# A change to a kernel

A Trainium2 kernel in raw Bass. Each change is traced through the code before it is run; then its result is given, and at the end why.

## The inputs

From the reference program:

~~~python
kernel_name = 'mk_lm_tower_d1_tok_ids2048_r4_d24526'
~~~

The reference program's inputs, by name, type and shape:

~~~text
x: int32 [16, 256]
L0_tok_emb: float32 [12500, 75]
L0_tok_W: float32 [75, 512]
L0_tok_b: float32 [512]
L0_attn_Wq: float32 [512, 512]
L0_attn_Wk: float32 [512, 128]
L0_attn_Wv: float32 [512, 128]
L0_attn_Wo: float32 [512, 512]
L0_ffn_A: float32 [64, 16, 512]
L0_ffn_B: float32 [64, 512, 16]
L0_ffn_W: float32 [512, 512]
L0_ffn_bias: float32 [512]
~~~

## The kernel

This version passes the check below. Parts that the changes do not touch are left out, as marked.

~~~python
from contextlib import ExitStack
import concourse.bass as bass
from concourse import mybir
F32 = mybir.dt.float32
F32R = mybir.dt.float32r
BF16 = mybir.dt.bfloat16
I32 = mybir.dt.int32
U32 = mybir.dt.uint32
ALU = mybir.AluOpType
ACT = mybir.ActivationFunctionType
AX = mybir.AxisListType
P = 128
HEADS = 16
KV = 4
# ... lines 15 to 19 left out
def tower_kernel(nc, ids, emb, w_tok, b_tok, w_q, w_k, w_v, w_o, a_t, b_t, w_t, bias, out):
    EMB = emb.shape[1]
    EA = EMB + 1
    D = w_tok.shape[1]
    DC = D // P
    NT = ids.shape[1]
    TT = 2
    S = TT * P
    NB = NT // TT
    HD = D // HEADS
    KD = KV * HD
    QKV = D + 2 * KD
    AR = a_t.shape[1]
    NA = AR // 16
    R = AR // NA
    RC = AR // P
    ROOT = float(D) ** 0.5
    QSCALE = float(HD) ** -0.5
# ... lines 38 to 40 left out
    with ExitStack() as ctx:
        def sb(name, shape, dt=F32):
            return ctx.enter_context(nc.sbuf_tensor(name, shape, dt))
        def psum(name, shape, dt=F32):
# ... lines 45 to 48 left out
        ps_small = psum("ps_small", [P, 512])
        ps_vec = psum("ps_vec", [P, 3, 512])
# ... lines 51 to 62 left out
        stage = shared_a[:, :].rearrange("p (i n) -> p i n", i=2)
        squares = shared_a[:, 0:AR]
        routed = squares
        u = shared_a[:, AR:2 * AR]
        result = shared_a[:, 4 * D:6 * D].rearrange("p (t n) -> p t n", t=TT)
        x = shared_a[:, 6 * D:8 * D].rearrange("p (t n) -> p t n", t=TT)
        shared_b = sb("shared_b", [P, 6 * D])
        w_qkv = shared_b[:, :].rearrange("p (c n) -> p c n", c=DC)
        h0 = shared_b[:, 0:TT * D].rearrange("p (t n) -> p t n", t=TT)
        h1 = shared_b[:, TT * D:2 * TT * D].rearrange("p (t n) -> p t n", t=TT)
        h0_next = shared_b[:, 2 * TT * D:3 * TT * D].rearrange("p (t n) -> p t n", t=TT)
        prob0 = sb("prob0", [P, 2, GROUP, S])
        prob1 = sb("prob1", [P, 2, GROUP, P])
        w_emb = prob1[:, 0, :, :].rearrange("p g s -> p (g s)")
        wc = prob0[:, 0, :, :].rearrange("p g s -> p (g s)")[:, 0:D]
        wc_t = prob0[:, 1, :, :].rearrange("p g s -> p (g s)")[:, 0:D].rearrange("p (c n) -> p c n", c=DC)
        w_mean = sb("w_mean", [P, 2])
        we_h = sb("we_h", [P, D], F32R)
        we_l = sb("we_l", [P, D], F32R)
        m_h = sb("m_h", [P, QKV], F32R)
        m_l = sb("m_l", [P, QKV], F32R)
        wo_h = sb("wo_h", [P, DC * D], F32R)
        wo_l = sb("wo_l", [P, DC * D], F32R)
        at_h = sb("at_h", [P, DC * AR], F32R)
        at_l = sb("at_l", [P, DC * AR], F32R)
        wt_h = sb("wt_h", [P, DC * D], F32R)
        wt_l = sb("wt_l", [P, DC * D], F32R)
        bt_h = sb("bt_h", [P, RC * D], F32R)
        bt_l = sb("bt_l", [P, RC * D], F32R)
        e_tok = sb("e_tok", [P, TT, EA])
        e_scaled = sb("e_scaled", [P, TT, EA])
        et_h = sb("et_h", [P, S], F32R)
        et_l = sb("et_l", [P, S], F32R)
        e2_h = sb("e2_h", [P, S], F32R)
# ... lines 97 to 101 left out
        q_h = sb("q_h", [P, TT, KV, P], F32R)
        q_l = sb("q_l", [P, TT, KV, P], F32R)
        k_h = sb("k_h", [P, S], F32R)
        k_l = sb("k_l", [P, S], F32R)
        q_stack = sb("q_stack", [P, TT, GROUP, KV, P], F32R)
        k_stack = sb("k_stack", [P, KV, S], F32R)
        v_tok = sb("v_tok", [P, TT, KD])
        row_max = sb("row_max", [P, TT, HEADS])
        m_rows_h = sb("m_rows_h", [TT * HEADS, P], F32R)
        m_rows_l = sb("m_rows_l", [TT * HEADS, P], F32R)
        rden = sb("rden", [P, S])
        o_t = sb("o_t", [P, 2, S])
        ot_h, ot_l = (q[:, :, :, :].rearrange("p t c q -> p (t c q)").rearrange("p (c s) -> p c s", c=KV) for q in (q_h, q_l))
        stats2 = sb("stats2", [P, TT, 6])
        mean_var2 = sb("mean_var2", [P, TT, 2])
        var_eps2 = sb("var_eps2", [P, TT])
        rstd2 = sb("rstd2", [P, TT])
        xt_h = sb("xt_h", [P, TT, DC, P], F32R)
        xt_l = sb("xt_l", [P, TT, DC, P], F32R)
        arrows = sb("arrows", [P, NA + TOPK])
        top8 = sb("top8", [P, 8])
        struck = sb("struck", [P, NA + TOPK])
        route = sb("route", [P, NA])
        v_sum = sb("v_sum", [P, R])
        ut_h = sb("ut_h", [P, RC, P], F32R)
        ut_l = sb("ut_l", [P, RC, P], F32R)
        passed = sem("passed")
        const_pool = sem("const_pool")
        const_dve = sem("const_dve")
        idx_in = sem("idx_in")
        small_in = sem("small_in")
        qkv_in = sem("qkv_in")
        bias_in = sem("bias_in")
        big_in = [sem("big_in0"), sem("big_in1")]
        set_dve = sem("set_dve")
        set_act = sem("set_act")
        set_pe = sem("set_pe")
        part_hi = sem("part_hi")
        part_lo = sem("part_lo")
# ... lines 141 to 144 left out
        etl_ready = sem("etl_ready")
        h0_done = sem("h0_done")
        h0_ready = sem("h0_ready")
# ... lines 148 to 164 left out
        stacked = [sem(f"stacked{j}") for j in range(KV)]
# ... lines 166 to 168 left out
        mh_ready = sem("mh_ready")
# ... lines 170 to 176 left out
        oth_ready = sem("oth_ready")
        otl_ready = sem("otl_ready")
# ... lines 179 to 198 left out
        utl_ready = sem("utl_ready")
# ... lines 200 to 202 left out
        def after(eng, s, b, per, k):
            n = b * per + k
            if isinstance(n, int) and n <= 0:
                return
            eng.wait_ge(s, n)
# ... lines 208 to 213 left out
        heads = [(g, c) for j in range(KV) for g in range(j + 1) for c in range(j + 1) if j in (g, c)]
        pieces = []
        for weight, hi, lo, n in ((w_o, wo_h, wo_l, 1), (a_t, at_h, at_l, 2), (w_t, wt_h, wt_l, 1), (b_t, bt_h, bt_l, 2)):
            src = weight.rearrange("(c p) n -> p c n", p=P)
            c = src.shape[1] // n
            for i in range(n):
                w = 4 * D
                pieces.append((src[:, i * c:(i + 1) * c, :], hi[:, i * w:(i + 1) * w], lo[:, i * w:(i + 1) * w]))
        block = ctx.enter_context(nc.Block())
        @block.sync
        def _(sp):
            sp.dma_start(idx_all[:, 0:NT], ids).then_inc(idx_in, 16)
            sp.dma_start(w_emb[0:EMB, :], w_tok).then_inc(small_in, 16)
            sp.dma_start(w_emb[EMB:EA, :], b_tok.rearrange("(o n) -> o n", o=1)).then_inc(small_in, 16)
            sp.dma_start(w_qkv[:, :, 0:D], w_q.rearrange("(c p) n -> p c n", p=P)).then_inc(qkv_in, 16)
            sp.dma_start(w_qkv[:, :, D:D + KD], w_k.rearrange("(c p) n -> p c n", p=P)).then_inc(qkv_in, 16)
            sp.dma_start(w_qkv[:, :, D + KD:QKV], w_v.rearrange("(c p) n -> p c n", p=P)).then_inc(qkv_in, 16)
            sp.dma_start(bias_rows[:, :], bias.rearrange("(o n) -> o n", o=1).broadcast_to([P, D])).then_inc(bias_in, 16)
            def load_piece(i):
                if i >= 2:
                    sp.wait_ge(part_lo, i - 1)
                src = pieces[i][0]
                dst = stage[:, i % 2, :].rearrange("p (c n) -> p c n", n=src.shape[2])
                sp.dma_start(dst, src).then_inc(big_in[i % 2], 16)
            load_piece(0)
            load_piece(1)
            def stack(b, j):
                if j == 0:
                    after_apart(sp, st_done, b - 1, 3 * KV, 3 * KV)
                    after_apart(sp, kl_ready, b, 1, 1)
                    after_apart(sp, ql_ready, b, 2, 2)
                rows = slice(HD * j, HD * (j + 1))
                for slot, part in enumerate((k_h, k_l, k_h)):
                    sp.dma_start(k_stack[HD * slot:HD * (slot + 1), j, :].bitcast(F32),
# ... lines 248 to 251 left out
            def stack_max(b):
                after_apart(sp, ml_ready, b, 1, 1)
                for slot, part in enumerate((m_rows_h, m_rows_l)):
                    row = q_stack[QSTACK + slot:QSTACK + slot + 1, :, :, :, :]
                    sp.dma_start(row.rearrange("o t g c q -> o (t g c) q").bitcast(F32),
                                 part[:, :].bitcast(F32)).then_inc(m_stacked, 16)
            def store(f, t):
                after_apart(sp, result_ready, f, TT, t + 1)
                sp.dma_start(out[bass.ds(f * S + t * P, P), :], result[:, t, :]).then_inc(stored[t], 16)
            def iteration(b, f, n):
                if f is not None:
                    store(f, 0)
                if b is not None:
                    stack_max(b)
                if n is not None:
                    stack(n, 0)
                if f is not None:
                    store(f, 1)
# ... lines 270 to 278 stand in the diff
            with sp.Fori(2, NB - 1) as b:
                iteration(b, b - 1, b + 1)
            iteration(NB - 1, NB - 2, None)
            iteration(None, NB - 1, None)
            for t in range(TT):
                sp.wait_ge(stored[t], 16 * NB)
        @block.gpsimd
        def _(pool):
# ... lines 287 to 290 left out
            nc.gpsimd.memset(e_tok[:, :, EMB:EA], 1.0).then_inc(const_pool, 1)
# ... lines 292 to 312 left out
            def rstd_attn(b):
                after_apart(pool, mv_ready, b, TT, TT)
# ... lines 315 to 324 stand in the diff
                after(pool, eps2_ready, b, TT, t + 1)
                nc.gpsimd.tensor_tensor(rstd2[:, t:t + 1], var_eps2[:, t:t + 1], minus_half[:, 0:1],
# ... lines 327 to 337 left out
            def iteration(b, f, n):
                if f is not None:
                    spread(f, 0)
                    spread(f, 1)
                if n is not None:
# ... lines 343 to 359 stand in the diff
                iteration(b, b - 1, b + 1)
            iteration(NB - 1, NB - 2, None)
            iteration(None, NB - 1, None)
            pool.wait_ge(gathered, (NB + 1) * 16 * TT)
        @block.scalar
        def _(act):
            def e_hi(b):
                after(act, et_done, b, 1, 1)
                nc.scalar.copy(et_h[0:EA, :], ps_small[0:EA, 0:S]).then_inc(eth_ready, 1)
            def h0_out(b):
                after(act, h0_moved, b, TT, 0)
                for t in range(TT):
                    after(act, h0_done, b, TT, t + 1)
                    nc.scalar.mul(h0_next[:, t, :], ps_vec[:, 0, :], ROOT).then_inc(h0_ready, 1)
            def h0_move(b):
                after(act, h0_ready, b, TT, TT)
                for t in range(TT):
                    after(act, h1_ready, b - 1, TT, t + 1)
                    nc.scalar.copy(h0[:, t, :], h0_next[:, t, :]).then_inc(h0_moved, 1)
            def e2_hi(b):
                after(act, e2t_done, b, 1, 1)
                nc.scalar.copy(e2_h[0:EA, :], ps_turn[0:EA, 0:S]).then_inc(e2h_ready, 1)
            def qkv_hi(b):
                for j in range(KV):
                    after(act, stacked[j], b - 1, n_stack, n_stack)
                after(act, k_done, b, 1, 1)
                nc.scalar.copy(k_h[:, :], ps_small[:, 0:S]).then_inc(kh_ready, 1)
                after(act, wo_done, b - 1, TT, TT)
                for i in range(2):
                    after(act, q_done, b, 2, i + 1)
                    nc.scalar.copy(q_h[:, :, 2 * i:2 * i + 2, :].rearrange("p t c q -> p c t q"),
                                   ps_vec[:, i, :].rearrange("p (c t q) -> p c t q", c=2, t=TT)).then_inc(qh_ready, 1)
                after(act, pv_done, b - 1, KV, KV)
                after(act, v_done, b, 1, 1)
                nc.scalar.copy(v_tok[:, :, :], ps_vec[:, 2, :].rearrange("p (t n) -> p t n", t=TT)[:, :, KD:2 * KD]).then_inc(v_ready, 1)
            def m_hi(b):
                after(act, mt_done, b, 1, 1)
                nc.scalar.mul(m_rows_h[:, :], ps_small[0:TT * HEADS, 0:P], -1.0).then_inc(mh_ready, 1)
            def exps(b, c):
                after(act, pv_done, b, KV, c - 1)
                for i in range(2):
                    after(act, st_done, b, 3 * KV, 3 * c + i + 1)
                    nc.scalar.activation(prob0[:, c % 2, 2 * i:2 * i + 2, :].rearrange("p g q -> p (g q)"),
                                         ps_pair[:, i, :], ACT.Exp, bias=ones[:, 0:1]).then_inc(exp_ready, 1)
                after(act, st_done, b, 3 * KV, 3 * c + 3)
                nc.scalar.activation(prob1[:, c % 2, :, :].rearrange("p g q -> p (g q)"), ps_small[:, :], ACT.Exp,
                                     bias=ones[:, 0:1]).then_inc(exp_ready, 1)
            def o_hi(b, c):
                after(act, o_ready, b, KV, c + 1)
                nc.scalar.copy(ot_h[:, c, :], o_t[:, c % 2, :]).then_inc(oth_ready, 1)
            def x_hi(f, t):
                after(act, acc_done, f - 1, TT, t + 1)
                after(act, xt_done, f, TT, t + 1)
                nc.scalar.copy(xt_h[:, t, :, :].rearrange("p c s -> p (c s)"), ps_turn[:, :]).then_inc(xh_ready, 1)
            def square(f, t, n):
# ... lines 415 to 418 left out
                nc.scalar.activation(squares[:, n * 512:(n + 1) * 512], ps_vec[:, t + n, :], ACT.Square).then_inc(sq_ready, 1)
            def ut_hi(f, t, h):
                if h == 0:
# ... lines 422 to 427 stand in the diff
                if f is not None:
                    x_hi(f, 1)
                    square(f, 0, 0)
                    square(f, 0, 1)
                    square(f, 1, 1)
# ... lines 433 to 438 stand in the diff
                    ut_hi(f, 1, 0)
# ... lines 440 to 445 stand in the diff
                    exps(b, 2)
                    o_hi(b, 0)
                if n is not None:
                    e2_hi(n)
                if b is not None:
                    exps(b, 3)
                    o_hi(b, 1)
                    o_hi(b, 2)
                    o_hi(b, 3)
                if n is not None:
                    qkv_hi(n)
                if b is not None:
                    x_hi(b, 0)
                if n is not None:
                    h0_move(n)
            act.wait_ge(small_in, 32)
            act.wait_ge(const_dve, 1)
# ... lines 463 to 479 stand in the diff
                iteration(b, b - 1, b + 1)
            iteration(NB - 1, NB - 2, None)
            iteration(None, NB - 1, None)
        @block.vector
        def _(dve):
            def e_lo(b):
                after(dve, eth_ready, b, 1, 1)
                nc.vector.tensor_tensor(et_l[0:EA, :], ps_small[0:EA, 0:S], et_h[0:EA, :].bitcast(F32),
                                        ALU.subtract).then_inc(etl_ready, 1)
            def norm_stats(b):
                for t in range(TT):
                    after(dve, h0_ready, b, TT, t + 1)
                    nc.vector.bn_stats(stats[:, t, :], h0_next[:, t, :]).then_inc(dve_attn, 1)
                for t in range(TT):
                    after_apart(dve, dve_attn, b, TT, t + 1)
                    nc.vector.bn_aggr(mean_var[:, t, :], stats[:, t, :]).then_inc(mv_ready, 1)
# ... lines 496 to 500 left out
            def e2_lo(b):
                after(dve, e2h_ready, b, 1, 1)
                nc.vector.tensor_tensor(e2_l[0:EA, :], ps_turn[0:EA, 0:S], e2_h[0:EA, :].bitcast(F32),
                                        ALU.subtract).then_inc(e2l_ready, 1)
            def k_lo(b):
                after(dve, kh_ready, b, 1, 1)
                nc.vector.tensor_tensor(k_l[:, :], ps_small[:, 0:S], k_h[:, :].bitcast(F32),
                                        ALU.subtract).then_inc(kl_ready, 1)
            def q_lo(b, i):
                after(dve, qh_ready, b, 2, i + 1)
                part = slice(2 * i, 2 * i + 2)
                nc.vector.tensor_tensor(q_l[:, :, part, :].rearrange("p t c q -> p c t q"),
                                        ps_vec[:, i, :].rearrange("p (c t q) -> p c t q", c=2, t=TT),
                                        q_h[:, :, part, :].rearrange("p t c q -> p c t q").bitcast(F32),
                                        ALU.subtract).then_inc(ql_ready, 1)
            def maximum(b, n):
                g, c = heads[n]
                col = KV * g + c
                after_apart(dve, s_done, b, HEADS, n + 1)
                nc.vector.tensor_tensor_reduce(out=ps_pair[:, n % 2, 0:P], in0=ps_pair[:, n % 2, 0:P], in1=mask[:, P:S],
                                               scale=1.0, scalar=-HUGE, op0=ALU.add, op1=ALU.max,
                                               accum_out=row_max[:, 0, col:col + 1])
                nc.vector.tensor_tensor_reduce(out=ps_pair[:, n % 2, S:2 * S], in0=ps_pair[:, n % 2, S:2 * S], in1=mask[:, :],
                                               scale=1.0, scalar=-HUGE, op0=ALU.add, op1=ALU.max,
                                               accum_out=row_max[:, 1, col:col + 1]).then_inc(max_ready, 1)
            def m_lo(b):
                after(dve, mh_ready, b, 1, 1)
                nc.vector.scalar_tensor_tensor(out=m_rows_l[:, :], in0=ps_small[0:TT * HEADS, 0:P], scalar=-1.0,
                                               in1=m_rows_h[:, :].bitcast(F32), op0=ALU.mult,
                                               op1=ALU.subtract).then_inc(ml_ready, 1)
            def normalise(b, c):
                od = ps_vec[:, 2 - c % 2, :]
                after(dve, pv_done, b, KV, c + 1)
                after(dve, o_ready, b, KV, c)
                nc.vector.reciprocal(rden[:, :], od[:, S:2 * S]).then_inc(rden_ready, 1)
# ... lines 536 to 541 stand in the diff
                after(dve, wo_done, b, TT, t + 1)
                nc.vector.tensor_tensor(h1[:, t, :], ps_pair[:, t, :], h0[:, t, :], ALU.add).then_inc(h1_ready, 1)
                after(dve, h1_ready, b, TT, t + 1)
# ... lines 545 to 547 left out
            def norm_x(b, t):
                after(dve, rstd2_ready, b, TT, t + 1)
                nc.vector.tensor_scalar(x[:, t, :], h1[:, t, :], mean_var2[:, t, 0:1], rstd2[:, t:t + 1],
                                        ALU.subtract, ALU.mult).then_inc(x_ready, 1)
            def x_lo(f, t):
                after(dve, xh_ready, f, TT, t + 1)
                nc.vector.tensor_tensor(xt_l[:, t, :, :].rearrange("p c s -> p (c s)"), ps_turn[:, :],
                                        xt_h[:, t, :, :].rearrange("p c s -> p (c s)").bitcast(F32),
                                        ALU.subtract).then_inc(xl_ready, 1)
            def routing(f, t):
# ... lines 558 to 573 left out
                nc.vector.tensor_tensor(routed[:, :].rearrange("p (a r) -> p a r", r=R),
                                        ps_vec[:, t:t + 2, :].rearrange("p i (a r) -> p (i a) r", r=R),
# ... lines 576 to 580 left out
            def ut_lo(f, t, h):
                after(dve, uth_ready, f, 2 * TT, 2 * t + h + 1)
                nc.vector.tensor_tensor(ut_l[:, 4 * h:4 * h + 4, :].rearrange("p c s -> p (c s)"), (ps_turn, ps_small)[h][:, :],
                                        ut_h[:, 4 * h:4 * h + 4, :].rearrange("p c s -> p (c s)").bitcast(F32),
                                        ALU.subtract).then_inc(utl_ready, 1)
            def finish(f, t):
# ... lines 587 to 598 stand in the diff
                if f is not None:
                    ut_lo(f, 0, 0)
                    ut_lo(f, 0, 1)
                if f is not None:
                    routing(f, 1)
                    finish(f, 0)
                if b is not None:
                    for i in range(6, 12):
# ... lines 607 to 641 stand in the diff
            nc.vector.memset(k_stack[QSTACK:P, :, :].bitcast(F32), 1.0).then_inc(const_dve, 1)
            dve.wait_ge(const_dve, 1)
            dve.wait_ge(set_act, 1)
            nc.vector.tensor_tensor(we_l[0:EA, :], w_emb[0:EA, :], we_h[0:EA, :].bitcast(F32), ALU.subtract).then_inc(set_dve, 1)
            nc.vector.tensor_reduce(out=w_mean[0:EA, 0:1], in_=w_emb[0:EA, :], axis=AX.X, op=ALU.add).then_inc(set_dve, 1)
            dve.wait_ge(set_dve, 2)
# ... lines 648 to 668 stand in the diff
                iteration(b, b - 1, b + 1)
            iteration(NB - 1, NB - 2, None)
            iteration(None, NB - 1, None)
        @block.tensor
        def _(pe):
            def passes(dst, chunks):
                n = 3 * len(chunks)
                i = 0
                for l_h, l_l, r_h, r_l in chunks:
                    for lhs, rhs in ((l_h, r_h), (l_h, r_l), (l_l, r_h)):
                        mm = nc.tensor.matmul(dst, lhs, rhs, start=(i == 0), stop=(i == n - 1))
                        i += 1
                return mm
            def e_turn(b):
                after(pe, gathered, b, 16 * TT, 16 * TT)
                after(pe, kl_ready, b - 1, 1, 1)
                for t in range(TT):
                    mm = nc.tensor.transpose(ps_small[0:EA, t * P:(t + 1) * P], e_tok[:, t, :], ident[:, :])
                mm.then_inc(et_done, 1)
            def h0_product(b, t):
                if t == 0:
                    after(pe, etl_ready, b, 1, 1)
                    after(pe, ql_ready, b - 1, 2, 2)
                    after(pe, routed_ready, b - 2, TT, 1)
                else:
                    after(pe, h0_ready, b, TT, 1)
                tok = slice(t * P, (t + 1) * P)
                passes(ps_vec[:, 0, :], [(et_h[:, tok], et_l[:, tok], we_h[:, :], we_l[:, :])]).then_inc(h0_done, 1)
            def e2_turn(b):
                after(pe, e2_ready, b, TT, TT)
                after(pe, utl_ready, b - 2, 2 * TT, 2 * TT)
                for t in range(TT):
                    mm = nc.tensor.transpose(ps_turn[0:EA, t * P:(t + 1) * P], e_scaled[:, t, :], ident[:, :])
                mm.then_inc(e2t_done, 1)
            def qkv_product(b):
# ... lines 704 to 706 left out
                passes(ps_small[:, 0:S], [(m_h[:, cols], m_l[:, cols], e2_h[:, :], e2_l[:, :])]).then_inc(k_done, 1)
                after(pe, h0_ready, b, TT, TT)
                after(pe, o_ready, b - 1, KV, KV)
                for c in range(KV):
                    cols = slice(c * P, (c + 1) * P)
                    mm = passes(ps_vec[:, c // 2, (c % 2) * S:(c % 2 + 1) * S],
                                [(m_h[:, cols], m_l[:, cols], e2_h[:, :], e2_l[:, :])])
                    if c % 2:
                        mm.then_inc(q_done, 1)
                for t in range(TT):
                    tok = slice(t * P, (t + 1) * P)
                    mm = passes(ps_vec[:, 2, t * 2 * KD:(t + 1) * 2 * KD],
                                [(e2_h[:, tok], e2_l[:, tok], m_h[:, D:QKV], m_l[:, D:QKV])])
                mm.then_inc(v_done, 1)
            def score(b, n):
# ... lines 722 to 726 left out
                else:
                    after(pe, max_ready, b, HEADS, n - 1)
                for t in range(TT):
                    mm = nc.tensor.matmul(ps_pair[:, n % 2, t * S:(t + 1) * S],
                                          q_stack[0:QSTACK, t, g, c, :], k_stack[0:QSTACK, c, :],
                                          start=True, stop=True)
                mm.then_inc(s_done, 1)
            def max_turn(b, f, n):
                after(pe, max_ready, b, HEADS, HEADS)
                if f is not None:
                    after(pe, utl_ready, f, 2 * TT, 2 * TT)
                elif n is not None:
                    after(pe, etl_ready, n, 1, 1)
                nc.tensor.transpose(ps_small[0:TT * HEADS, 0:P], row_max[:, :, :].rearrange("p t h -> p (t h)"),
                                    ident[:, :]).then_inc(mt_done, 1)
            def scores_t(b, c):
                if c == 0:
                    after(pe, m_stacked, b, n_mrow, n_mrow)
                for i in range(2):
                    if c > 0:
                        after(pe, exp_ready, b, 3 * KV, 3 * (c - 1) + i + 1)
                    nc.tensor.matmul(ps_pair[:, i, :], k_stack[0:STACK, c, 0:P], q_stack[0:STACK, :, 2 * i:2 * i + 2, c, :].rearrange("p t g q -> p g t q"),
                                     start=True, stop=True)
                    nc.tensor.matmul(ps_pair[:, i, :].rearrange("p (g q) -> p g q", g=2)[:, :, 0:P], ident_b[:, :],
                                     mask_t[:, :].unsqueeze(1).broadcast_to([P, 2, P]), start=False, stop=True,
                                     skip_group_check=True).then_inc(st_done, 1)
                if c > 0:
                    after(pe, exp_ready, b, 3 * KV, 3 * c)
                nc.tensor.matmul(ps_small[:, :], k_stack[0:STACK, c, P:S], q_stack[0:STACK, 1, :, c, :],
                                 start=True, stop=False)
                nc.tensor.matmul(ps_small[:, :], ident_b[:, :], mask_t[:, :].unsqueeze(1).broadcast_to([P, GROUP, P]),
                                 start=False, stop=True).then_inc(st_done, 1)
            def values(b, f, c):
                after(pe, exp_ready, b, 3 * KV, 3 * c + 3)
# ... lines 761 to 764 left out
                elif c > 1:
                    after(pe, o_ready, b, KV, c - 1)
                od = ps_vec[:, 2 - c % 2, :]
                for what in range(2):
                    for t in range(TT):
                        for g in range(GROUP):
# ... lines 771 to 773 left out
                            mm = nc.tensor.matmul(od[rows, what * S + t * P:(what + 1) * S], lhs, rhs,
                                                  start=(t == 0), stop=(t == 1), tile_position=(0, HD * g))
                mm.then_inc(pv_done, 1)
            def out_chunk(b, t, c):
# ... lines 778 to 781 left out
                for j, (lhs, rhs) in enumerate(((ot_h, wo_h), (ot_h, wo_l), (ot_l, wo_h))):
                    mm = nc.tensor.matmul(ps_pair[:, t, :], lhs[:, c, tok], rhs[:, w], start=(c == 0 and j == 0),
                                          stop=(c == DC - 1 and j == 2))
                if c == DC - 1:
                    mm.then_inc(wo_done, 1)
            def x_turn(f, t):
# ... lines 788 to 792 left out
                for c in range(DC):
                    mm = nc.tensor.transpose(ps_turn[:, c * P:(c + 1) * P], x[:, t, c * P:(c + 1) * P], ident[:, :])
                mm.then_inc(xt_done, 1)
            def vec_chunk(f, b, t, i):
# ... lines 797 to 810 left out
                for j, (lhs, rhs) in enumerate(((xt_h, at_h), (xt_h, at_l), (xt_l, at_h))):
                    mm = nc.tensor.matmul(ps_vec[:, t + n, :], lhs[:, t, c, :], rhs[:, w], start=(c == 0 and j == 0),
                                          stop=(c == DC - 1 and j == 2))
                if c == DC - 1:
                    mm.then_inc(vec_done, 1)
            def base_chunk(f, t, c):
                if c == 0:
                    after(pe, result_ready, f, TT, t)
                w = slice(c * D, (c + 1) * D)
                for j, (lhs, rhs) in enumerate(((xt_h, wt_h), (xt_h, wt_l), (xt_l, wt_h))):
                    nc.tensor.matmul(ps_acc[:, :], lhs[:, t, c, :], rhs[:, w], start=(c == 0 and j == 0), stop=False)
            def u_turn(f, b, n, t, h):
# ... lines 823 to 832 left out
                for i in range(4):
                    k = 4 * h + i
                    mm = nc.tensor.transpose((ps_turn, ps_small)[h][:, i * P:(i + 1) * P], u[:, k * P:(k + 1) * P], ident[:, :])
                mm.then_inc(ut_done, 1)
            def delta_chunk(f, t, k):
# ... lines 838 to 840 left out
                for j, (lhs, rhs) in enumerate(((ut_h, bt_h), (ut_h, bt_l), (ut_l, bt_h))):
                    mm = nc.tensor.matmul(ps_acc[:, :], lhs[:, k, :], rhs[:, w], start=False,
                                          stop=(k == RC - 1 and j == 2))
                if k == RC - 1:
                    mm.then_inc(acc_done, 1)
            def iteration(b, f, n):
# ... lines 847 to 861 left out
                for i in range(DC):
                    if f is not None:
                        vec_chunk(f, b, 1, DC + i)
# ... lines 865 to 872 left out
                if n is not None:
                    h0_product(n, 0)
                if f is not None:
                    for k in range(RC):
                        delta_chunk(f, 0, k)
# ... lines 878 to 884 stand in the diff
                        score(b, 9 + 2 * i)
# ... lines 886 to 891 stand in the diff
                    for k in range(0, 5):
                        delta_chunk(f, 1, k)
                if b is not None:
                    scores_t(b, 0)
                if f is not None:
                    delta_chunk(f, 1, 5)
                if b is not None:
                    scores_t(b, 1)
                    values(b, f, 0)
                if n is not None:
                    e2_turn(n)
                if b is not None:
                    scores_t(b, 2)
                    values(b, f, 1)
                    scores_t(b, 3)
                    values(b, f, 2)
                    values(b, f, 3)
                    for c in range(DC):
                        for t in range(TT):
                            out_chunk(b, t, c)
# ... lines 912 to 915 left out
                if f is not None:
                    for k in range(6, RC):
                        delta_chunk(f, 1, k)
            pe.wait_ge(const_pool, 11)
            pe.wait_ge(const_dve, 1)
            pe.wait_ge(set_dve, 4)
# ... lines 922 to 942 stand in the diff
            iteration(NB - 1, NB - 2, None)
            iteration(None, NB - 1, None)
# ... lines 945 to 972 left out
~~~

## The check

Each version is built for the chip and then run in the instruction-level simulator with its race detector on. The run must end, and the outputs must be finite and agree with the reference within bounds. A version can fail by a data race, a semaphore race, a deadlock, NaN or inf, wrong values, a read of memory that it has not written, or a refusal by the build. The simulator fills memory that was never written with NaN and refuses most reads of bytes that still belong to an earlier tile.

## Change 1, to the kernel above

~~~diff
--- before.py
+++ after.py
@@ -270,9 +270,10 @@
                 if n is not None:
                     for j in range(1, KV):
                         stack(n, j)
+            load_piece(2)
             for j in range(KV):
                 stack(0, j)
-            for i in range(2, len(pieces)):
+            for i in range(3, len(pieces)):
                 load_piece(i)
             iteration(0, None, 1)
             iteration(1, 0, 2)
@@ -315,10 +316,6 @@
                 nc.gpsimd.tensor_scalar_add(var_eps[:, :], mean_var[:, :, 1], EPS).then_inc(eps_ready, 1)
                 after(pool, eps_ready, b, 1, 1)
                 nc.gpsimd.tensor_tensor(rstd[:, :], var_eps[:, :], minus_half[:, :], ALU.pow).then_inc(rstd_ready, 1)
-            def o_lo(b, c):
-                after(pool, oth_ready, b, KV, c + 1)
-                nc.gpsimd.tensor_tensor(ot_l[:, c, :], o_t[:, c % 2, :], ot_h[:, c, :].bitcast(F32),
-                                        ALU.subtract).then_inc(otl_ready, 1)
             def rstd_ffn(b, t):
                 after_apart(pool, mv2_ready, b, TT, t + 1)
                 nc.gpsimd.tensor_scalar_add(var_eps2[:, t:t + 1], mean_var2[:, t, 1:2], EPS).then_inc(eps2_ready, 1)
@@ -343,17 +340,15 @@
                     rstd_attn(n)
                     gather(n + 1)
                 if b is not None:
-                    for c in range(KV):
-                        o_lo(b, c)
                     for t in range(TT):
                         rstd_ffn(b, t)
                     for t in range(TT):
                         add_bias(b, t)
             pool.wait_ge(idx_in, 16)
-            pool.wait_ge(bias_in, 16)
             gather(0)
             rstd_attn(0)
             gather(1)
+            pool.wait_ge(bias_in, 16)
             iteration(0, None, 1)
             iteration(1, 0, 2)
             with pool.Fori(2, NB - 1) as b:
@@ -422,6 +417,9 @@
                     after(act, acc_done, f, TT, t)
                 after(act, ut_done, f, 2 * TT, 2 * t + h + 1)
                 nc.scalar.copy(ut_h[:, 4 * h:4 * h + 4, :].rearrange("p c s -> p (c s)"), (ps_turn, ps_small)[h][:, :]).then_inc(uth_ready, 1)
+            def split(i):
+                act.wait_ge(big_in[i % 2], 16 * (i // 2 + 1))
+                nc.scalar.copy(pieces[i][1], stage[:, i % 2, :]).then_inc(part_hi, 1)
             def iteration(b, f, n):
                 if n is not None:
                     e_hi(n)
@@ -433,6 +431,9 @@
                     square(f, 1, 0)
                     ut_hi(f, 0, 0)
                     ut_hi(f, 0, 1)
+                else:
+                    split(2)
+                    split(3)
                 if n is not None:
                     h0_out(n)
                 if f is not None:
@@ -440,6 +441,9 @@
                     ut_hi(f, 1, 1)
                 if b is not None:
                     m_hi(b)
+                if f is None:
+                    split(4)
+                    split(5)
                 if b is not None:
                     exps(b, 0)
                     exps(b, 1)
@@ -463,17 +467,16 @@
             nc.scalar.copy(we_h[0:EA, :], w_emb[0:EA, :]).then_inc(set_act, 1)
             act.wait_ge(set_pe, 1)
             nc.scalar.copy(wc_t[:, :, 0:EA], ps_turn[:, :].rearrange("p (c n) -> p c n", c=DC)[:, :, 0:EA]).then_inc(set_act, 1)
-            act.wait_ge(set_pe, 2)
-            nc.scalar.mul(m_h[0:EA, 0:D], ps_vec[0:EA, 0, :], QSCALE).then_inc(set_act, 1)
-            nc.scalar.copy(m_h[0:EA, D:QKV], ps_vec[0:EA, 1, 0:QKV - D]).then_inc(set_act, 1)
             e_hi(0)
             h0_out(0)
+            split(0)
+            act.wait_ge(set_pe, 2)
+            nc.scalar.mul(m_h[0:EA, 0:D], ps_vec[0:EA, 1, :], QSCALE).then_inc(set_act, 1)
+            nc.scalar.copy(m_h[0:EA, D:QKV], ps_vec[0:EA, 2, 0:QKV - D]).then_inc(set_act, 1)
             e2_hi(0)
             h0_move(0)
             qkv_hi(0)
-            for i, (_, hi, _lo) in enumerate(pieces):
-                act.wait_ge(big_in[i % 2], 16 * (i // 2 + 1))
-                nc.scalar.copy(hi, stage[:, i % 2, :]).then_inc(part_hi, 1)
+            split(1)
             iteration(0, None, 1)
             iteration(1, 0, 2)
             with act.Fori(2, NB - 1) as b:
@@ -536,6 +539,10 @@
                 after(dve, otl_ready, b, KV, c - 1)
                 after(dve, rden_ready, b, KV, c + 1)
                 nc.vector.tensor_tensor(o_t[:, c % 2, :], od[:, 0:S], rden[:, :], ALU.mult).then_inc(o_ready, 1)
+            def o_lo(b, c):
+                after(dve, oth_ready, b, KV, c + 1)
+                nc.vector.tensor_tensor(ot_l[:, c, :], o_t[:, c % 2, :], ot_h[:, c, :].bitcast(F32),
+                                        ALU.subtract).then_inc(otl_ready, 1)
             def residual(b, t):
                 after(dve, hb_ready, b - 1, TT, t + 1)
                 after(dve, h0_moved, b, TT, t + 1)
@@ -587,12 +594,19 @@
                 after(dve, hb_ready, f, TT, t + 1)
                 after(dve, acc_done, f, TT, t + 1)
                 nc.vector.tensor_tensor(result[:, t, :], ps_acc[:, :], result[:, t, :], ALU.add).then_inc(result_ready, 1)
+            def split(i):
+                _, hi, lo = pieces[i]
+                dve.wait_ge(part_hi, i + 1)
+                nc.vector.tensor_tensor(lo, stage[:, i % 2, :], hi.bitcast(F32), ALU.subtract).then_inc(part_lo, 1)
             def iteration(b, f, n):
                 if n is not None:
                     e_lo(n)
                 if f is not None:
                     x_lo(f, 1)
                     routing(f, 0)
+                else:
+                    split(2)
+                    split(3)
                 if b is not None:
                     for i in range(6):
                         maximum(b, i)
@@ -607,35 +621,46 @@
                         maximum(b, i)
                 if f is not None:
                     ut_lo(f, 1, 0)
-                    ut_lo(f, 1, 1)
                 if b is not None:
                     for i in range(12, HEADS):
                         maximum(b, i)
                     m_lo(b)
+                if f is not None:
+                    ut_lo(f, 1, 1)
+                else:
+                    split(4)
                 if n is not None:
                     norm_stats(n)
                     e_scale(n)
+                if f is None:
+                    split(5)
                 if b is not None:
                     normalise(b, 0)
                 if n is not None:
                     e2_lo(n)
                 if b is not None:
-                    for c in range(1, KV):
-                        normalise(b, c)
+                    normalise(b, 1)
+                    o_lo(b, 0)
+                    normalise(b, 2)
+                    o_lo(b, 1)
+                    normalise(b, 3)
+                    o_lo(b, 2)
+                    o_lo(b, 3)
                     residual(b, 0)
+                if n is not None:
+                    k_lo(n)
+                if b is not None:
                     norm_x(b, 0)
+                if n is not None:
+                    q_lo(n, 0)
+                    q_lo(n, 1)
+                if b is not None:
+                    x_lo(b, 0)
                     residual(b, 1)
-                if n is not None:
-                    k_lo(n)
-                    q_lo(n, 0)
-                if b is not None:
-                    x_lo(b, 0)
-                if n is not None:
-                    q_lo(n, 1)
+                if f is not None:
+                    finish(f, 1)
                 if b is not None:
                     norm_x(b, 1)
-                if f is not None:
-                    finish(f, 1)
             for m in (we_h, we_l, m_h, m_l, et_h, et_l, e2_h, e2_l):
                 nc.vector.memset(m[64:P, :].bitcast(F32), 0.0)
             nc.vector.memset(arrows[:, NA:NA + TOPK], HUGE)
@@ -648,21 +673,20 @@
             nc.vector.tensor_scalar(w_mean[0:EA, 1:2], w_mean[0:EA, 0:1], 1.0 / D, None, ALU.mult).then_inc(set_dve, 1)
             dve.wait_ge(set_dve, 3)
             nc.vector.tensor_scalar(wc[0:EA, :], w_emb[0:EA, :], w_mean[0:EA, 1:2], None, ALU.subtract).then_inc(set_dve, 1)
+            e_lo(0)
+            split(0)
+            norm_stats(0)
             dve.wait_ge(set_act, 4)
-            nc.vector.scalar_tensor_tensor(out=m_l[0:EA, 0:D], in0=ps_vec[0:EA, 0, :], scalar=QSCALE,
+            nc.vector.scalar_tensor_tensor(out=m_l[0:EA, 0:D], in0=ps_vec[0:EA, 1, :], scalar=QSCALE,
                                            in1=m_h[0:EA, 0:D].bitcast(F32), op0=ALU.mult, op1=ALU.subtract).then_inc(set_dve, 1)
-            nc.vector.tensor_tensor(m_l[0:EA, D:QKV], ps_vec[0:EA, 1, 0:QKV - D], m_h[0:EA, D:QKV].bitcast(F32),
+            nc.vector.tensor_tensor(m_l[0:EA, D:QKV], ps_vec[0:EA, 2, 0:QKV - D], m_h[0:EA, D:QKV].bitcast(F32),
                                     ALU.subtract).then_inc(set_dve, 1)
-            e_lo(0)
-            norm_stats(0)
             e_scale(0)
             e2_lo(0)
             k_lo(0)
             for i in range(2):
                 q_lo(0, i)
-            for i, (_, hi, lo) in enumerate(pieces):
-                dve.wait_ge(part_hi, i + 1)
-                nc.vector.tensor_tensor(lo, stage[:, i % 2, :], hi.bitcast(F32), ALU.subtract).then_inc(part_lo, 1)
+            split(1)
             iteration(0, None, 1)
             iteration(1, 0, 2)
             with dve.Fori(2, NB - 1) as b:
@@ -878,7 +902,7 @@
                 if n is not None:
                     h0_product(n, 1)
                 for i in range(DC):
-                    if f is not None:
+                    if f is not None and i < DC - 1:
                         base_chunk(f, 1, i)
                     if b is not None:
                         score(b, 8 + 2 * i)
@@ -886,6 +910,8 @@
                     if f is not None and i == 1:
                         u_turn(f, b, n, 1, 0)
                         u_turn(f, b, n, 1, 1)
+                if f is not None:
+                    base_chunk(f, 1, DC - 1)
                 if b is not None:
                     max_turn(b, f, n)
                 if f is not None:
@@ -922,21 +948,22 @@
             for c in range(DC):
                 mm = nc.tensor.transpose(ps_turn[:, c * P:c * P + EA], wc[0:EA, c * P:(c + 1) * P], ident[0:EA, 0:EA])
             mm.then_inc(set_pe, 1)
+            e_turn(0)
+            h0_product(0, 0)
+            h0_product(0, 1)
             pe.wait_ge(set_act, 2)
             pe.wait_ge(qkv_in, 48)
             for n, (lo, hi) in enumerate(((0, D), (D, QKV))):
                 for c in range(DC):
-                    mm = nc.tensor.matmul(ps_vec[0:EA, n, 0:hi - lo], wc_t[:, c, 0:EA], w_qkv[:, c, lo:hi],
+                    mm = nc.tensor.matmul(ps_vec[0:EA, 1 + n, 0:hi - lo], wc_t[:, c, 0:EA], w_qkv[:, c, lo:hi],
                                           start=(c == 0), stop=(c == DC - 1))
             mm.then_inc(set_pe, 1)
+            e2_turn(0)
             pe.wait_ge(set_dve, 6)
-            e_turn(0)
-            h0_product(0, 0)
-            h0_product(0, 1)
-            e2_turn(0)
             qkv_product(0)
+            pe.wait_ge(part_lo, 1)
+            iteration(0, None, 1)
             pe.wait_ge(part_lo, len(pieces))
-            iteration(0, None, 1)
             iteration(1, 0, 2)
             with pe.Fori(2, NB - 1) as b:
                 iteration(b, b - 1, b + 1)
~~~

### Trace

1. The hunks in order.
- SP: `load_piece(2)` moves ahead of `stack(0, j)`. Touches stage slot 0, `part_lo`, `big_in[0]`.
- Pool: `o_lo` is removed, and `bias_in` is awaited after `gather(1)`.
- ACT: `split(i)` is added and spread over setup and iteration 0. `e_hi(0)` and `h0_out(0)` move ahead of the `set_pe` 2 wait. `m_h` is read from `ps_vec` banks 1 and 2.
- DVE: `o_lo` and `split` arrive. `ut_lo(f, 1, 1)` moves behind `m_lo(b)`. `k_lo`, `q_lo`, `x_lo` and `finish` are reordered. `e_lo(0)`, `split(0)` and `norm_stats(0)` move ahead of `m_l`.
- PE: `base_chunk(f, 1, DC - 1)` moves behind the last scores. `e_turn(0)` and both `h0_product(0, t)` go ahead of the weight product, which moves to banks 1 and 2. The `part_lo` wait is split into 1 and 6.

2. Sizes. `ps_vec[0:EA, 1, :]` is 512 wide and goes to `m_h[0:EA, 0:D]`, so D = 512. Then DC = 4, HD = 32, KD = 128, QKV = 768. `pieces` has 1 + 2 + 1 + 2 = 6 entries of 4D = 2048 columns. `shared_b` is 6D = 3072 columns wide.

3. SP loading: can it lock? `load_piece(2)` waits for `part_lo` 1, which DVE's `split(0)` gives after ACT's `split(0)`, whose own wait is for `big_in[0]` 16. `load_piece(3)` waits for 2, from `split(1)` after `q_lo(0, 1)`, with nothing from `stack(0)` needed. `load_piece(4)` and `load_piece(5)` wait for 3 and 4, from `split(2)` and `split(3)`, which stand in iteration 0 before any `maximum`. SP reaches `stack_max(0)` after that. This closes.

4. Stage slot 1 overlaps `result` (4D:6D) and `x` (6D:8D). In iteration 0 DVE runs `split(5)` before `normalise(0, 0)`, so before `residual` and `norm_x`. ACT's reading of the slot is ordered before it by `dve.wait_ge(part_hi, i + 1)`. The body of `add_bias` is left out, so its own wait is not visible.

5. PE weights: iteration 0 has f None and of the pieces uses only `wo_h` and `wo_l`, which are piece 0, covered by `pe.wait_ge(part_lo, 1)`. The other pieces are covered by the wait for 6 before `iteration(1, 0, 2)`.

6. PSUM in setup: `h0_product(0, t)` uses bank 0 of `ps_vec` and the weight product banks 1 and 2. `qkv_product(0)` overwrites banks 1 and 2 only after `set_dve` 6, which follows both `m_l` reads, with ACT's reads before that by `set_act` 4. `e2_turn(0)` writes `ps_turn` after PE's wait for `set_act` 2, hence after the `wc_t` copy. The banks hold.

7. SBUF in setup: which bytes does the early `h0_out(0)` write? It issues `nc.scalar.mul(h0_next[:, t, :], ps_vec[:, 0, :], ROOT)`. `h0_next = shared_b[:, 2 * TT * D:3 * TT * D]`, columns 2048 to 3071. `w_qkv = shared_b[:, :]` with c = 4, so chunk 2 is 1536 to 2303 and chunk 3 is 2304 to 3071. For t = 0 the write covers 2048 to 2559: the K and V columns of chunk 2 (2048 to 2303) and Q columns of chunk 3. For t = 1 it covers 2560 to 3071, the rest of chunk 3. So it lands on live weights.

8. Does something order that write against the three SP loads into `w_qkv`? ACT waits in setup for `small_in` 32, `const_dve` 1 and `set_pe` 1, then in `e_hi` for `et_done` and in `h0_out` for `h0_done`. `after(act, h0_moved, b, TT, 0)` has n = 0 and returns. PE reaches `h0_done` through `const_pool`, `const_dve`, `set_dve`, `gathered` and `etl_ready`. The only printed consumer of `qkv_in` is `pe.wait_ge(qkv_in, 48)`, now after both `h0_product` calls. Thus nothing orders ACT's write of `h0_next` against the DMA's write of the same bytes. Issue order on SP helps nothing: the Trainium skill's DMA page makes the completion semaphore the ordering a kernel has.

9. And against PE's reads? The t = 0 write precedes them, since `h0_product(0, 1)` waits for `h0_ready` 1. The t = 1 write waits for `h0_done` 2, after which PE goes on to read `w_qkv[:, c, lo:hi]` for c = 3 with no wait for `h0_ready` 2. `set_act` 2 is given before `e_hi(0)`, so it orders nothing here. That is a second unordered pair. DVE's early `norm_stats(0)` reads `h0_next`, which the same late DMA may have overwritten. Before the change, ACT waited for `set_pe` 2 first, which came after all reads of `w_qkv`. The moved order loses this.

10. DVE `o_lo`: `normalise(b, 2)` needs `otl_ready` 1, and `o_lo(b, 0)` stands before it; `normalise(b, 3)` needs 2 and `o_lo(b, 1)` stands before it. `o_lo(b, c)` waits for `oth_ready`, from ACT's `o_hi`, whose own wait is for `o_ready`. `o_lo` reads `o_t` and `ot_h` in SBUF with matching shapes, legal for the Vector engine. This closes.

11. `ut_lo(f, 1, 1)` behind `m_lo(b)`: does `max_turn` need it? In iteration(1, 0, 2), f = 0: `after(pe, utl_ready, f, 2 * TT, 2 * TT)` waits for 4. DVE gives 1 and 2 by `ut_lo(0, 0, h)`, 3 by `ut_lo(0, 1, 0)`, and 4 by `ut_lo(0, 1, 1)`, now after `m_lo(1)`. `m_lo(1)` waits for `mh_ready` 2, from ACT's `m_hi(1)`, which waits for `mt_done` 2, from PE's `max_turn(1, 0, 2)`. PE waits for DVE's fourth increment, and DVE stands before it. The cycle closes on every schedule: a deadlock, in iteration 1. Iteration 0 takes the `elif` branch with `etl_ready` and escapes it.

12. `base_chunk(f, 1, 3)` moves after the scores but remains before `delta_chunk(f, 1, 0)`, so `ps_acc` keeps its start and accumulation order. The `bias_in` wait still precedes `iteration(0, None, 1)`. Both close.

13. Weighing. Two faults stand: the unordered writes over `w_qkv` in setup, and the cycle at `max_turn` in iteration 1. Both hold on every schedule. The setup accesses execute before iteration 1 starts, so the race detector should meet them first. Wrong weights would follow from the overwriting too, yet later. The forecast is a data race on `shared_b` between `h0_out(0)` and the `w_qkv` loads or reads, with the deadlock as the next candidate.

Verdict before the run: it fails with a data race (chance of passing: 2 in 100).

### Result

The version failed with a data race.

~~~text
RaceCondition: Single-core race (core 0)
WRITE(shared_b) without proper synchronization with prior op WRITE(shared_b) that updates qkv_in to 16, but this WRITE only waited on qkv_in >= 0. The prior op is SDMA packets on HWDGE queue of SP (qSPDynamicHW) engines 0,1,2,3,4,5,6,7,8,9,10,11,12,13,14,15 (#3 on engine 0).
Prior Instruction I-55 :  SP DMACopy out=[dt.float32@shared_b_set:[[3072, 128], [768, 4], [1, 512]]] in=[dt.float32@w_q_set:[[512, 128], [65536, 4], [1, 512]]] queue=qSPDynamicHW mode=Copy oob_is_err=True cce_op=AluOpType.bypass single_packet=False ant_dge_precooked=True  update:S[qkv_in]+=16
Current Instruction I-470 : ACT Activation wait:S[h0_done]>=1 out=[dt.float32@shared_b_set+2048:[[3072, 128], [1, 512]]] in=[dt.float32@ps_vec_set:[[1536, 128], [1, 512]], 0, 22.627416997969522, 0] func=ActivationFunctionType.Identity  update:S[h0_ready]++1
~~~

## Trying a fix

Steps 7 to 9 found it: I-470, the early `h0_out(0)`, writes `shared_b` from 2048 while I-55, which raises `qkv_in` to 16, is unawaited. It must follow `set_pe` 2, with `h0_product(0, 1)` behind the weight product. Step 11's `utl_ready` cycle needs `ut_lo(f, 1, 1)` ahead of `m_lo(b)`.

~~~diff
--- before.py
+++ after.py
@@ -469,7 +469,7 @@
             nc.scalar.copy(wc_t[:, :, 0:EA], ps_turn[:, :].rearrange("p (c n) -> p c n", c=DC)[:, :, 0:EA]).then_inc(set_act, 1)
             e_hi(0)
-            h0_out(0)
             split(0)
             act.wait_ge(set_pe, 2)
+            h0_out(0)
             nc.scalar.mul(m_h[0:EA, 0:D], ps_vec[0:EA, 1, :], QSCALE).then_inc(set_act, 1)
             nc.scalar.copy(m_h[0:EA, D:QKV], ps_vec[0:EA, 2, 0:QKV - D]).then_inc(set_act, 1)
@@ -625,8 +625,9 @@
                     for i in range(12, HEADS):
                         maximum(b, i)
+                if f is not None:
+                    ut_lo(f, 1, 1)
+                if b is not None:
                     m_lo(b)
-                if f is not None:
-                    ut_lo(f, 1, 1)
-                else:
+                if f is None:
                     split(4)
                 if n is not None:
@@ -951,5 +952,4 @@
             e_turn(0)
             h0_product(0, 0)
-            h0_product(0, 1)
             pe.wait_ge(set_act, 2)
             pe.wait_ge(qkv_in, 48)
@@ -959,4 +959,5 @@
                                           start=(c == 0), stop=(c == DC - 1))
             mm.then_inc(set_pe, 1)
+            h0_product(0, 1)
             e2_turn(0)
             pe.wait_ge(set_dve, 6)
~~~

`set_pe` 2 follows the loads and every PE read of `w_qkv`, so both `h0_next` writes come after them. PE gives it before needing `h0_ready` 1, so no setup cycle arises. The fourth `utl_ready` now precedes `m_lo(b)`, while the last scores need only `max_ready`. The main risk is a second fault: the new place of `k_lo(n)` before `norm_x(b, 0)` rests on left-out PE lines, likely with `qkv_product(n)` first. A pass is expected. Chance of passing: 82 in 100.

The patched version passed the check.

The run of the patched version met neither fault, though no run tested the `ut_lo` hunk alone and the patched version was not run on a chip. The patch cures the overlap and the cycle. It gives up having `h0_out(0)`, `h0_product(0, 1)` and `norm_stats(0)` ahead of the weight product. `ut_lo(f, 1, 1)` could also return ahead of the last `maximum` loop. The forecast guessed at PE's left-out lines.

## Why change 1 failed

Bytes that several views share may take a new write only after the loads into them have landed and their readers are done. The Trainium skill's DMA page says that only the full completion increment shows landed data. Before change 1, ACT's wait for `set_pe` 2 supplied both.

The second rule is that an increment which an engine awaits must not stand behind work that needs that engine's next signal. Before the change, `ut_lo(f, 1, 1)` stood ahead of `m_lo(b)`.

The race is real on a chip too (not run). If the load lands first, PE reads overwritten weights, because `h0_product(0, 1)` waits for that write before the product. If it lands later, it overwrites `h0_next` before `h0_move(0)` copies it. In either case the cycle of step 11 would then keep the kernel from ending.

The trace in hindsight. Steps 7 and 8 decided it. The message settles the pair of the `w_q` load and the t = 0 write; the t = 1 write against PE's reads in step 9 follows from the code and was not shown by a run.

Step 11's deadlock also holds in the code. No run showed it, since the race stopped the failing version first and the patched version mends both.

Step 4 left `add_bias` open, its wait being left out; the patched version keeps that order and passed.

To carry over. When setup work is moved ahead of a semaphore wait, compute the columns of each buffer that the moved instruction writes and check which DMA loads and reads of aliased views that wait had ordered.
